# A change to a kernel

A Trainium2 kernel in Tile. Each change is traced through the code before it is run; then its result is given, and at the end why.

## The inputs

From the reference program:

~~~python
kernel_name = 'mk_macaron_d1_jaxref_r8_867f2d'
_drawn_inputs = setup_inputs
def setup_inputs(seed: int=0):
    np.random.seed(seed)
    _w = jnp.asarray
    def _L0_attn_setup():
        import jax, jax.numpy as jnp
        import numpy as np
        B, L, D = (2, 256, 128)
        H, HD = (16, 64)
        LD = 32
        key = jax.random.key(seed)
        ks = jax.random.split(key, 6)
        s = lambda fan_in: 1.0 / np.sqrt(fan_in)
        x_bld = jax.random.normal(ks[0], (B, L, D), dtype=jnp.float32)
        Wq = jax.random.normal(ks[1], (D, H, HD), dtype=jnp.float32) * s(D)
        Wkv_down = jax.random.normal(ks[2], (D, LD), dtype=jnp.float32) * s(D)
        Wk_up = jax.random.normal(ks[3], (LD, H, HD), dtype=jnp.float32) * s(LD)
        Wv_up = jax.random.normal(ks[4], (LD, H, HD), dtype=jnp.float32) * s(LD)
        Wout = jax.random.normal(ks[5], (H, HD, D), dtype=jnp.float32) * s(H * HD)
        return {'x_bld': x_bld, 'Wq': Wq, 'Wkv_down': Wkv_down, 'Wk_up': Wk_up, 'Wv_up': Wv_up, 'Wout': Wout}
    _L0_attn_in = _L0_attn_setup()
    def _L0_ffn_setup():
        import jax, jax.numpy as jnp
        import numpy as np
        INT4_QMAX = 7.0
        def simulate_quantize_int4(w):
            scale = jnp.max(jnp.abs(w)) / INT4_QMAX
            q = jnp.clip(jnp.round(w / scale), -8.0, 7.0)
            return q * scale
        key = jax.random.key(seed)
        k_x, k_w, k_bias, k_a, k_b = jax.random.split(key, 5)
        d_in, features, rank = (128, 128, 16)
        x = jax.random.normal(k_x, (4, 1024, d_in), dtype=jnp.float32)
        kernel = jax.random.normal(k_w, (d_in, features), dtype=jnp.float32)
        bias = jax.random.normal(k_bias, (features,), dtype=jnp.float32)
        a = jax.random.normal(k_a, (d_in, rank), dtype=jnp.float32) * (1.0 / np.sqrt(d_in))
        b = jax.random.normal(k_b, (rank, features), dtype=jnp.float32) * 0.01
        return {'x': x, 'kernel': kernel, 'bias': bias, 'a': a, 'b': b}
    _L0_ffn_in = _L0_ffn_setup()
    _d = {'L0_attn_x_bld': _L0_attn_in['x_bld'], 'L0_attn_Wq': _L0_attn_in['Wq'], 'L0_attn_Wkv_down': _L0_attn_in['Wkv_down'], 'L0_attn_Wk_up': _L0_attn_in['Wk_up'], 'L0_attn_Wv_up': _L0_attn_in['Wv_up'], 'L0_attn_Wout': _L0_attn_in['Wout'], 'L0_ffn_kernel': _L0_ffn_in['kernel'], 'L0_ffn_bias': _L0_ffn_in['bias'], 'L0_ffn_a': _L0_ffn_in['a'], 'L0_ffn_b': _L0_ffn_in['b']}
    _x0 = _d['L0_attn_x_bld']
    _d['L0_attn_x_bld'] = jax.random.normal(jax.random.fold_in(jax.random.key(seed), 1), (16, 512, 128), dtype=_x0.dtype)
    del _x0
    return _d
def setup_inputs(seed=0):
    import zlib
    import numpy as np
    out = dict(_drawn_inputs(seed))
    spreads = {}
    factors = {'L0_ffn_a': 8.0, 'L0_ffn_b': 8.0}
    for name, (base, spread) in spreads.items():
        noise = np.random.default_rng([zlib.crc32(name.encode()), seed]).standard_normal(out[name].shape)
        drawn = base * np.exp(spread * noise) if base else spread * noise
        out[name] = jnp.asarray(drawn.astype(out[name].dtype))
    for name, factor in factors.items():
        out[name] = (out[name] * factor).astype(out[name].dtype)
    return out
~~~

## The kernel

This version passes the check below. Parts that the changes do not touch are left out, as marked.

~~~python
import math
from collections import deque
from contextlib import ExitStack
import concourse.bass as bass
import concourse.tile as tile
from concourse import bass_isa, mybir
from concourse.bass import ts
from concourse.masks import make_causal_mask, make_identity
from concourse._compat import with_exitstack
F32 = mybir.dt.float32
BF16 = mybir.dt.bfloat16
AF = mybir.ActivationFunctionType
ALU = mybir.AluOpType
AX = mybir.AxisListType
PSUM = bass.MemoryType.PSUM
P = 128
EPS = 1e-5
MASK = -1e30
ROUND = 12582912.0
@with_exitstack
def macaron_kernel(
    ctx: ExitStack,
# ... lines 23 to 34 left out
):
    nc = tc.nc
    B, L, D = x.shape
    LD = wkv.shape[1]
    R = ffn_b.shape[0]
    HD = 64
    H = wq_t.shape[0] // HD
    NT = L // P
    NW = H * HD // P
    HG = P // LD
    NG = H // HG
    assert D == P and NT * P == L and L <= 512 and HG == 4 and H % HG == 0
    scale = HD**-0.5
    assert scale == 0.125
    const = ctx.enter_context(tc.tile_pool(name="const", bufs=1))
    small = ctx.enter_context(tc.tile_pool(name="small", bufs=6))
    io = ctx.enter_context(tc.tile_pool(name="io", bufs=3))
    act2 = ctx.enter_context(tc.tile_pool(name="act2", bufs=2))
    probs = ctx.enter_context(tc.tile_pool(name="probs", bufs=2))
    dram = ctx.enter_context(tc.tile_pool(name="dram", bufs=4, space=bass.MemoryType.DRAM))
    ps_t = ctx.enter_context(tc.tile_pool(name="ps_t", bufs=4, space=PSUM))
    ps_s = ctx.enter_context(tc.tile_pool(name="ps_s", bufs=2, space=PSUM))
    def bank(name):
        return ps_t.tile([P, 512], F32, tag="tx", name=name)
    def two_banks(name):
        return ps_s.tile([P, 2, 512], F32, tag="sx", name=name)
    between = deque()
    def take(name):
        return between.popleft()(name) if between else bank(name)
    ctx.enter_context(tc.manual_schedule())
    nc.scalar.preload_act_table_set("natural_log_exp_and_others")
    def load_x(b):
        x_sb = io.tile([P, NT, D], F32, tag="x", name=f"x_{b}")
        nc.sync.dma_start(x_sb, x[b].rearrange("(t p) d -> p t d", p=P))
        return x_sb
    def load_blocks(src, name):
        z = act2.tile([P, L // LD, LD], F32, tag=f"z_{name[0]}", name=f"z_{name}", bufs=2 if name[0] == "a" else 1)
        for j in range(HG):
            nc.sync.dma_start(
                z[ts(j, LD), :, :], src.rearrange("(n r) d -> r n d", r=LD)[:, :, ts(j, LD)]
            )
        return z
    xs, zs = {0: load_x(0)}, {0: None}
    w_sb = const.tile([P, D], F32, tag="w_sb", name="w_sb")
    nc.scalar.dma_start(w_sb, ffn_w)
    a_sb = const.tile([R, D], F32, tag="a_sb", name="a_sb")
    nc.scalar.dma_start(a_sb, ffn_a_t)
    b_sb = const.tile([R, D], F32, tag="b_sb", name="b_sb")
    nc.scalar.dma_start(b_sb, ffn_b)
    bias_sb = const.tile([P, D], F32, tag="bias_sb", name="bias_sb")
    nc.scalar.dma_start(bias_sb, ffn_bias.partition_broadcast(P))
    wkv_sb = const.tile([P, LD], F32, tag="wkv_sb", name="wkv_sb")
    nc.scalar.dma_start(wkv_sb, wkv)
    def load_heads(src, n, name):
        t = const.tile([P, NW, n], F32, tag=name, name=name)
        nc.sync.dma_start(t, src.rearrange("(t p) n -> p t n", p=P))
        return t
    wq_sb = load_heads(wq_t, D, "wq_sb")
    wk_sb = load_heads(wk_t, LD, "wk_sb")
    xs[1] = load_x(1)
    zs[1] = load_blocks(x[1], "a1")
    wv_sb = load_heads(wv_t, LD, "wv_sb")
    wo_sb = load_heads(wout, D, "wo_sb")
    ident = const.tile([P, P], F32, tag="ident", name="ident")
    make_identity(nc, ident)
    ones_f = const.tile([P, P], F32, tag="ones_f", name="ones_f")
    nc.vector.memset(ones_f, 1.0)
    terms = []
    for k in range(2):
        t3 = const.tile([P, NT, P], BF16, tag=f"terms{k}", name=f"terms{k}")
        nc.vector.memset(t3, 0.0)
        terms.append(t3)
    ones_u = const.tile([P, 2, P], BF16, tag="ones_u", name="ones_u")
    eps = const.tile([P, 1], F32, tag="eps", name="eps")
    nc.vector.memset(eps, EPS)
    centre = const.tile([P, P], F32, tag="centre", name="centre")
    nc.vector.tensor_scalar(centre, ident, -1.0 / D, None, ALU.add)
    ident_b = const.tile([P, P], BF16, tag="ident_b", name="ident_b")
    nc.vector.tensor_copy(ident_b, ident)
    eye_b = const.tile([P, LD], BF16, tag="eye_b", name="eye_b")
    for h in range(HG):
        rows = slice(h * LD, (h + 1) * LD)
        nc.vector.tensor_copy(eye_b[rows, :], ident[rows, ts(h, LD)])
    eye2_b = const.tile([P, 2, LD], BF16, tag="eye2_b", name="eye2_b")
    for k in range(2):
        nc.vector.tensor_copy(eye2_b[:, k, :], eye_b)
    for u in range(2):
        pick = const.tile([P, 1], F32, tag=f"pick{u}", name=f"pick{u}")
        nc.vector.tensor_reduce(pick, ident.rearrange("p (h c) -> p c h", c=LD)[:, 3 * u : 3 * u + 3, :], AX.XY, ALU.max)
        nc.vector.tensor_scalar(ones_u[:, u, :], ones_f, pick, None, ALU.mult)
    mask_w = const.tile([P, NT, P], BF16, tag="mask_w", name="mask_w")
    nc.gpsimd.memset(mask_w, 0.0)
    def masks():
        for h in range(HG):
            rows = slice(h * LD, (h + 1) * LD)
            nc.gpsimd.affine_select(
                mask_w[rows, :, :], mask_w[rows, :, :], pattern=[[-LD, NT], [1, P]],
                compare_op=ALU.is_ge, fill=MASK, base=0, channel_multiplier=-1,
            )
    def keep_clock(n):
        idle = bank("idle")
        for _ in range(n):
            nc.tensor.matmul(idle[:, :P], lhsT=ident, rhs=ident, start=True, stop=True)
    def split(v, n, name):
        c = const.tile([P, n], F32, tag=f"{name}_c", name=f"{name}_c")
        hi = const.tile([P, n], F32, tag=f"{name}_hi", name=f"{name}_hi")
        lo = const.tile([P, n], F32, tag=f"{name}_lo", name=f"{name}_lo")
        nc.vector.tensor_scalar(c, v, 4097.0, None, ALU.mult)
        nc.vector.tensor_tensor(hi, c, v, ALU.subtract)
        nc.vector.tensor_tensor(hi, c, hi, ALU.subtract)
        nc.vector.tensor_tensor(lo, v, hi, ALU.subtract)
        return hi, lo
    def divisor(den, name):
        rden = const.tile([P, 1], F32, tag=f"{name}_r", name=f"{name}_r")
        nc.vector.reciprocal(rden, den)
        nden = const.tile([P, 1], F32, tag=f"{name}_n", name=f"{name}_n")
        nc.vector.tensor_scalar(nden, den, -1.0, None, ALU.mult)
        return (rden, *split(nden, 1, f"{name}_sd"))
    def divide(num, den, n, name):
        rden, d_hi, d_lo = den
        q = const.tile([P, n], F32, tag=f"{name}_q", name=f"{name}_q")
        nc.vector.tensor_scalar(q, num, rden, None, ALU.mult)
        q_hi, q_lo = split(q, n, f"{name}_sq")
        rest = const.tile([P, n], F32, tag=f"{name}_e", name=f"{name}_e")
        nc.vector.scalar_tensor_tensor(rest, q_hi, d_hi, num, ALU.mult, ALU.add)
        nc.vector.scalar_tensor_tensor(rest, q_hi, d_lo, rest, ALU.mult, ALU.add)
        nc.vector.scalar_tensor_tensor(rest, q_lo, d_hi, rest, ALU.mult, ALU.add)
        nc.vector.scalar_tensor_tensor(rest, q_lo, d_lo, rest, ALU.mult, ALU.add)
        nc.vector.scalar_tensor_tensor(q, rest, rden, q, ALU.mult, ALU.add)
        return q
    seven = const.tile([P, 1], F32, tag="seven", name="seven")
    nc.vector.memset(seven, 7.0)
    seven = divisor(seven, "qs")
    w_eff = const.tile([P, D], F32, tag="w_eff", name="w_eff")
    def largest_of_rows():
        wmax = const.tile([P, 1], F32, tag="wmax", name="wmax")
        nc.vector.tensor_reduce(wmax, w_sb, AX.X, ALU.max, apply_absolute_value=True)
        return wmax
    def largest_weight(wmax):
        tp = take("wmax_t")
        nc.tensor.transpose(tp[:1, :P], wmax, ident)
        top = const.tile([1, 1], F32, tag="wtop", name="wtop")
        nc.vector.tensor_reduce(top, tp[:1, :P], AX.X, ALU.max)
        row = const.tile([1, P], F32, tag="wrow", name="wrow")
        nc.vector.tensor_scalar(row, ones_f[:1, :], top, None, ALU.mult)
        tp = take("wrow_t")
        nc.tensor.transpose(tp[:, :1], row, ident[:1, :1])
        wmax_all = const.tile([P, 1], F32, tag="wmax_all", name="wmax_all")
        nc.vector.tensor_copy(wmax_all, tp[:, :1])
        return wmax_all
    def quantised(qscale, ab):
        quant = divide(w_sb, divisor(qscale, "qw"), D, "qw")
        nc.vector.tensor_scalar(quant, quant, ROUND, -ROUND, ALU.add, ALU.add)
        nc.vector.tensor_scalar(quant, quant, 7.0, -8.0, ALU.min, ALU.max)
        nc.vector.tensor_scalar(quant, quant, qscale, None, ALU.mult)
        nc.vector.tensor_tensor(w_eff, ab[:, :D], quant, ALU.add)
        nc.vector.tensor_scalar(w_eff, w_eff, 0.5, None, ALU.mult)
    w_mid = const.tile([P, D], F32, tag="w_mid", name="w_mid")
    def centred():
        mid = take("w_mid_ps")
        nc.tensor.matmul(mid[:, :D], lhsT=centre, rhs=w_eff, start=True, stop=True)
        nc.vector.tensor_copy(w_mid, mid[:, :D])
    wqk = const.tile([P, NW, 2, LD], F32, tag="wqk", name="wqk")
    wqk_flat = wqk.rearrange("p t r c -> p (t r c)")
    wqk_raw = act2.tile([P, L], F32, tag="osb", name="wqk_raw", bufs=4)[:, : NW * 2 * LD].rearrange(
        "p (t r c) -> p t r c", r=2, c=LD)
    wqk_ps = two_banks("wqk_ps")
    def query_weights():
        for t in range(NW):
            for r in range(2):
                rows = slice(r * HD, (r + 1) * HD)
                nc.tensor.matmul(
                    wqk_ps[:, r, ts(t, LD)], lhsT=wq_sb[rows, t, :], rhs=wk_sb[rows, t, :],
                    start=True, stop=True,
                )
    def query_weights_out():
        for r in range(2):
            nc.scalar.activation(
                wqk_raw[:, :, r, :], wqk_ps[:, r, : NW * LD].rearrange("p (t c) -> p t c", c=LD), AF.Copy, scale=scale
            )
    def centred_query_weights():
        mid = bank("wqk_mid")
        product(mid, centre, wqk_raw.rearrange("p t r c -> p (t r c)"))
        nc.scalar.copy(wqk_flat, mid)
    wvo = const.tile([P, NG, D], F32, tag="wvo", name="wvo")
    def value_weights():
        for r in range(2):
            rows = slice(r * HD, (r + 1) * HD)
            acc = take(f"wvo_ps{r}")
            for g in range(NG):
                for j in range(r, HG, 2):
                    nc.tensor.matmul(
                        acc[ts(j, LD), ts(g, D)], lhsT=wv_sb[rows, (g * HG + j) // 2, :],
                        rhs=wo_sb[rows, (g * HG + j) // 2, :], start=True, stop=True,
                    )
            for j in range(r, HG, 2):
                nc.vector.tensor_copy(
                    wvo[ts(j, LD), :, :], acc[ts(j, LD), : NG * D].rearrange("p (g d) -> p g d", d=D)
                )
            yield
    wkv4 = const.tile([P, HG, LD], F32, tag="wkv4", name="wkv4")
    wkv4_flat = wkv4.rearrange("p j c -> p (j c)")
    def latent_weights():
        mid = bank("wkv_mid")[:, :LD]
        nc.tensor.matmul(mid, lhsT=centre, rhs=wkv_sb, start=True, stop=True)
        nc.scalar.copy(wkv4, mid.unsqueeze(1).to_broadcast([P, HG, LD]))
    bias_bc = bias_sb.unsqueeze(1).to_broadcast([P, NT, D])
    COLUMNS = {"c": 0, "b": NT, "a": 2 * NT}
    def ln_tile(name):
        return {
            "name": name,
            "stats": small.tile([P, 3 * NT, nc.vector.BN_STATS_DIM], F32, tag="stats", name=f"st_{name}", bufs=4),
            "mv": small.tile([P, 3 * NT, 2], F32, tag="mv", name=f"mv_{name}", bufs=4),
            "y": small.tile([P, 3 * NT], F32, tag="y", name=f"y_{name}", bufs=4),
            "e": small.tile([P, 3 * NT], F32, tag="e", name=f"e_{name}", bufs=4),
            "r": small.tile([P, 3 * NT], F32, tag="r", name=f"r_{name}", bufs=4),
        }
    def ln_stats(src, ln, what, blocks):
        c = COLUMNS[what]
        for t in blocks:
            nc.vector.bn_stats(ln["stats"][:, c + t, :], src[:, t, :])
        for t in blocks:
            nc.vector.bn_aggr(ln["mv"][:, c + t, :], ln["stats"][:, c + t, :])
    def columns(ln, whats):
        c = [COLUMNS[w] for w in whats]
        cols = slice(min(c), max(c) + NT)
        return [ln[k][:, cols] for k in ("y", "e", "r")] + [ln["mv"][:, cols, 1]]
    def ln_rstd(ln, whats):
        y, _, _, var = columns(ln, whats)
        nc.scalar.activation(y, var, AF.Ln, bias=eps)
        nc.scalar.activation(y, y, AF.Exp, scale=-0.5)
    def ln_newton(ln, whats):
        y, e, r, var = columns(ln, whats)
        nc.vector.scalar_tensor_tensor(e, var, EPS, y, ALU.add, ALU.mult)
        nc.vector.scalar_tensor_tensor(e, e, -0.5, y, ALU.mult, ALU.mult)
        nc.vector.scalar_tensor_tensor(r, e, 1.5, y, ALU.add, ALU.mult)
    def rstd(ln, what, t):
        return ln["r"][:, COLUMNS[what] + t : COLUMNS[what] + t + 1]
    def ln_scale(src, name, ln):
        xn = act2.tile([P, NT, D], F32, tag="xn", name=f"xn_{name}")
        for t in range(NT):
            nc.scalar.activation(xn[:, t, :], src[:, t, :], AF.Copy, scale=rstd(ln, "b", t))
        return xn
    def by_way_of_dram(src, name):
        there = dram.tile([L, D], F32, tag=f"blocks_{name[0]}", name=f"blocks_{name}", bufs=2)
        nc.sync.dma_start(there.rearrange("(t p) d -> p t d", p=P), src)
        return load_blocks(there, name)
    def turn_blocks(z, name, tag):
        xt = act2.tile([P, L], F32, tag=tag, name=f"{tag}_{name}")
        nc.vector.transpose(xt, z.rearrange("p n c -> p (n c)"))
        return xt
    def turn(src, name, tag):
        tp = take(f"tp_{name}")
        for t in range(NT):
            nc.tensor.transpose(tp[:, ts(t, P)], src[:, t, :], ident)
        xt = act2.tile([P, L], F32, tag=tag, name=f"{tag}_{name}")
        nc.scalar.copy(xt, tp[:, :L])
        return xt
    def with_bias(src, name, engine):
        xb = act2.tile([P, NT, D], F32, tag="xb", name=f"xb_{name}")
        engine.tensor_tensor(xb, src, bias_bc, ALU.add)
        return xb
    def product(dst, w, mv, start=True, stop=True):
        for h in range(HG):
            nc.tensor.matmul(
                dst[ts(h, LD), :], lhsT=w[:, ts(h, LD)], rhs=mv, start=start, stop=stop, skip_group_check=True
            )
    def ffn(xt, ln, xb, name, tag, bufs):
        fp = take(f"fp_{name}").rearrange("p (t d) -> p t d", d=D)
        for t in range(NT):
            product(fp[:, t, :], xt[:, ts(t, P)], w_mid)
        dst = io.tile([P, NT, D], F32, tag=tag, name=f"{tag}_{name}", bufs=bufs)
        for t in range(NT):
            nc.vector.scalar_tensor_tensor(
                dst[:, t, :], fp[:, t, :], rstd(ln, name[0], t), xb[:, t, :], ALU.mult, ALU.add
            )
        return dst
    lns = {}
    def ln_of(what, b):
        w = b + {"c": 2, "b": -2, "a": -3}[what]
        if w not in lns:
            lns[w] = ln_tile(f"w{w}")
        return lns[w]
    def normalised(w):
        whats = [k for k, b in (("c", w - 2), ("b", w + 2), ("a", w + 3)) if 0 <= b < (B - 2 if k == "c" else B)]
        if not whats:
            return
        ln_rstd(lns[w], whats)
        yield
        ln_newton(lns[w], whats)
        yield
    def front(b, st):
        x_sb, z = xs.pop(b), zs.pop(b)
        na, nb = f"a{b}", f"b{b}"
        la = ln_of("a", b) if b > 2 else early["a", b]
        lb = ln_of("b", b) if b > 1 else early["b", b]
        if 0 < b < B - 1:
            xs[b + 1] = load_x(b + 1)
            zs[b + 1] = load_blocks(x[b + 1], f"a{b + 1}")
        ln_stats(x_sb, la, "a", (0, 1))
        yield
        ln_stats(x_sb, la, "a", (2, 3))
        yield
        if b == 0:
            xt = turn(x_sb, na, "xt_a")
            yield
        xb = with_bias(x_sb, na, nc.gpsimd if b > 1 else nc.vector)
        yield
        if b:
            xt = turn_blocks(z, na, "xt_a")
            yield
        x1 = st["x1"] = ffn(xt, la, xb, na, "x1", 5)
        yield
        ln_stats(x1, lb, "b", (0, 1))
        yield
        ln_stats(x1, lb, "b", (2, 3))
        yield
        xn = ln_scale(x1, nb, lb)
        if b:
            z = by_way_of_dram(xn, nb)
        yield
        xnt = turn_blocks(z, nb, "xnt_b") if b else turn(xn, nb, "xnt_b")
        yield
        mp = take(f"kt_ps_{b}")
        product(mp[:, :L], wkv4_flat, xnt)
        kt = st["kt"] = act2.tile([P, L], F32, tag="kt", name=f"kt_{b}", bufs=3)
        nc.vector.tensor_copy(kt, mp[:, :L])
        def query(g):
            mp = take(f"qt_ps_{b}_{g}")
            product(mp, wqk_flat[:, ts(g, P)], xnt)
            if g % 2 == 0:
                st["qt", g] = act2.tile([P, 2, L], F32, tag="qt", name=f"qt_{b}_{g}", bufs=4)
            nc.scalar.copy(st["qt", g - g % 2][:, g % 2, :], mp)
        yield
        query(0)
        yield
        query(1)
        yield
        query(2)
        yield
        query(3)
        yield
        mp = take(f"lat_ps_{b}")[:, : NT * LD].rearrange("p (t c) -> p t c", c=LD)
        for t in range(NT):
            nc.tensor.transpose(mp[:, t, :], kt[:LD, ts(t, P)], ident[:LD, :LD])
        lat = st["lat"] = act2.tile([P, NT, LD], F32, tag="lat", name=f"lat_{b}", bufs=3)
        nc.vector.tensor_copy(lat, mp)
        yield
    FRONT_STEPS = (-31, -30.5, -28, -21, -19.25, -16, -16, -13, -9, -3.25, -2, -1, 3, 4, 5.75)
    SECOND_STEPS = (-9.5, -8.5, -7, -4, -3.25, -2, -1, 3, 4, 5.75)
    THIRD_STEPS = (-18.5, -18.5, -18, -17.5, -17.25, -16, -16) + FRONT_STEPS[7:]
    FOURTH_STEPS = (-27, -26, -25) + FRONT_STEPS[3:]
    TAIL_STEPS = (1.75, 2.5, 2.75, 3.5, 7, 7, 7.75)
    NORMALISED_STEPS = (5, 6)
    def tail(b, st, late=False):
        x2 = io.tile([P, NT, D], F32, tag="x2", name=f"x2_{b}")
        nm = f"c{b}"
        ln = ln_tile(nm) if late else ln_of("c", b)
        for half in (0, 1):
            yp = take(f"yp_{b}_{half}")[:, : 2 * D]
            for t in (0, 1):
                for g in range(NG):
                    product(yp[:, ts(t, D)], st["ot"][:, g, ts(2 * half + t, P)], wvo[:, g, :],
                            t == 0 and g == 0, g == NG - 1)
            nc.vector.tensor_tensor(
                x2[:, ts(half, 2), :], yp.rearrange("p (t d) -> p t d", d=D), st["x1"][:, ts(half, 2), :], ALU.add
            )
            if half and not late:
                z = by_way_of_dram(x2, nm)
            yield
            ln_stats(x2, ln, "c", (2 * half, 2 * half + 1))
            yield
        if late:
            xt = turn(x2, nm, "xt_c")
            yield
            ln_rstd(ln, "c")
            yield
            ln_newton(ln, "c")
        xb = with_bias(x2, nm, nc.gpsimd)
        yield
        if not late:
            xt = turn_blocks(z, nm, "xt_c")
            yield
        x3 = ffn(xt, ln, xb, nm, "x3", 3)
        nc.sync.dma_start(out[b].rearrange("(t p) d -> p t d", p=P), x3)
        yield
    STEP = ((0, 0), (1, 0), (2, 0), (1, 1), (0, 1))
    T_BLOCKS = (((0, 0, 512, 0),), ((3, 384, 128, 0), (1, 128, 384, P)))
    def s_parts(sc, st, g, kind, u, pair, masks_last):
# ... lines 424 to 426 left out
        for s in range(NT):
            for k in range(2):
                rows = ts(2 * pair + k, LD)
                small_.append((diag[:, k, :, ts(s, LD)], mask_w[rows, s, :],
                               eye2_b[rows, : diag.shape[2], :], not masks_last and s == 0, masks_last))
        for i, v, col in (((3, u, 0),), ((2, u, 0), (0, u, 384)), ((1, 0, 0), (1, 1, 256)))[kind]:
            n = (i + 1) * P
            for k in range(2):
                rows = ts(2 * pair + k, LD)
                large.append((sc[:, k, col : col + n], st["qt", g][rows, v, ts(i, P)], st["kt"][rows, :n],
                              masks_last and len(large) < 2, not masks_last))
        return large + small_ if masks_last else small_ + large
    def t_parts(sc, st, g, kind, u, pair, maxima_last=False):
        first = not maxima_last
        small_, large = [], []
        for k in range(2):
            h = 2 * pair + k
            rows = ts(h, LD)
            tx = sc[k]
            if kind < 2:
                for n_, (j, q0, n, col) in enumerate(T_BLOCKS[kind]):
                    small_.append((tx[:, col : col + n], ones_u[h * LD : h * LD + 6, u, :],
                                   st["rows", g][h * LD : h * LD + 6, q0 : q0 + n],
                                   first and n_ == 0, maxima_last))
                    large.append((tx[:, col : col + n], st["kt"][rows, ts(j, P)],
                                  st["qt", g][rows, u, q0 : q0 + n], maxima_last and n_ == 0, first))
            else:
                both = tx.rearrange("p (b u n) -> p u b n", b=2, u=2)
# ... lines 455 to 466 left out
    def probabilities(st, g, kind):
        if ("pt", kind, g) not in st:
            st["pt", kind, g] = probs.tile(
                [P, 4, HG, P], F32, tag=f"pt{kind}", name=f"pt{kind}_{st['b']}_{g}", bufs=1 if kind == 2 else 2
            )
        return st["pt", kind, g]
    def merge(*streams):
        at = [0.0] * len(streams)
        streams = [deque(seq) for seq in streams]
        while any(streams):
            k = min((k for k in range(len(streams)) if streams[k]), key=lambda k: at[k])
            for _ in range(2):
                dst, w, mv, first, last = streams[k].popleft()
                nc.tensor.matmul(dst, lhsT=w, rhs=mv, start=first, stop=last, skip_group_check=True)
            at[k] += math.prod(mv.shape[1:]) * (1 if mv.dtype == BF16 else 4)
    def find_maxima(sx, st, g, kind, u, pair):
        if ("nmax", g) not in st:
            st["nmax", g] = small.tile([P, NT, HG, 2], F32, tag="nmax", name=f"nmax_{st['b']}_{g}")
# ... lines 485 to 495 left out
    def exponentials(tx, st, g, kind, u, pair):
        pt = probabilities(st, g + (u if kind < 2 else 0), kind)
        if isinstance(tx, list):
            for k in range(2):
                nc.scalar.activation(
                    pt[:, :, 2 * pair + k, :], tx[k].rearrange("p (b n) -> p b n", n=P), AF.Exp
                )
        else:
            nc.scalar.activation(
                pt[:, :, ts(pair, 2), :].rearrange("p b k n -> p k b n"),
                tx.rearrange("p k (b n) -> p k b n", n=P), AF.Exp,
            )
    def zeros(st, g, kind, u, heads=slice(0, 4)):
        pt = st["pt", kind, g + (u if kind < 2 else 0)]
        diag = pt[:, : (1 if kind == 0 else 2), heads].rearrange("p b k n -> p (b k) n")
        nc.gpsimd.affine_select(
            diag, diag, pattern=[[0, diag.shape[1]], [1, P]], compare_op=ALU.is_ge,
            fill=0.0, base=0, channel_multiplier=-1,
        )
    def burst(n, s_at, t_at):
# ... lines 516 to 534 left out
        if t_at:
            zeros(*t_at, *t_kind)
    def late_burst(t_at, i, apart=True):
        t_kind = STEP[i]
        name = f"tx_late{i}"
        tt = [[bank(name), bank(name)] if apart else two_banks(name), two_banks(name)]
        merge(*(t_parts([tt[k][:, j, :] for j in range(2)] if k or not apart else tt[k], *t_at, *t_kind, k)
                for k in range(2)))
        for k in range(2):
            exponentials(tt[k], *t_at, *t_kind, k)
            if i == 4:
                zeros(*t_at, *t_kind, ts(k, 2))
        if i < 4:
            zeros(*t_at, *t_kind)
    def maxima(st, g):
        t3 = terms[g // 2 % 2].rearrange("p i (h c) -> p (i h) c", c=LD)
        left = st["nmax", g].rearrange("p i h u -> p (i h) u")
        term = [t3[:, :, r : r + 4 : 3] for r in range(3)]
        rests = [small.tile([P, NT * HG, 2], F32, tag=f"rest{r}", name=f"rest{r}_{st['b']}_{g}") for r in range(2)]
        nc.gpsimd.tensor_copy(term[0], left)
        nc.gpsimd.tensor_tensor(rests[0], left, term[0], ALU.subtract)
        nc.gpsimd.tensor_copy(term[1], rests[0])
        nc.gpsimd.tensor_tensor(rests[1], rests[0], term[1], ALU.subtract)
        nc.gpsimd.tensor_copy(term[2], rests[1])
    def maxima_t(st, g):
        tp = take(f"mt_{st['b']}_{g}")
        for i in range(NT):
            product(tp[:, ts(i, P)], terms[g // 2 % 2][:, i, :], ident_b)
        rows = st["rows", g] = act2.tile([P, L], BF16, tag="rows", name=f"rows_{st['b']}_{g}", bufs=2)
        nc.scalar.copy(rows, tp)
    def add_01(st, g, k):
        if k == 0:
            st["b01", g] = probs.tile([P, 3, HG, P], F32, tag="b01", name=f"b01_{st['b']}_{g}")
        flat = [t.rearrange("p b k n -> p (b k n)")[:, ts(k, 6 * P)] for t in (
            st["b01", g], st["pt", 0, g][:, 1:], st["pt", 1, g][:, 1:])]
        nc.gpsimd.tensor_tensor(*flat, ALU.add)
    def add_2(st, g, u):
        b01 = st["b01", g + u][:, 1]
        nc.gpsimd.tensor_tensor(b01, b01, st["pt", 2, g][:, u], ALU.add)
    def add_23(st, g, u):
        both = st["b23", g + u] = probs.tile([P, HG, P], F32, tag="b23", name=f"b23_{st['b']}_{g + u}")
        nc.gpsimd.tensor_tensor(both, st["pt", 2, g][:, 2 + u], st["pt", 1, g + u][:, 0], ALU.add)
    def blocks(dst, w, tile_, start=False):
        for h in range(HG):
            mv = tile_[:, :, h, :]
            nc.tensor.matmul(
                dst[ts(h, LD), :].rearrange("p (b n) -> p b n", n=P), lhsT=w[h] if isinstance(w, list) else w,
                rhs=mv, start=start, stop=True, skip_group_check=True,
            )
    def of_group(st, g, u):
        return st["pt", 2, g].rearrange("p (b u) k n -> p u b k n", u=2)[:, u]
    def values(st, g, u, o_ps=None):
        keep, o_ps = o_ps is not None, o_ps or take(f"o_{st['b']}_{g + u}")
        p0, p1, lat = st["pt", 0, g + u], st["pt", 1, g + u], st["lat"]
        blocks(o_ps, lat[:, 0, :], p0, start=True)
        blocks(o_ps[:, P:], lat[:, 1, :], p1[:, 1:])
        blocks(o_ps[:, 256:], lat[:, 2, :], of_group(st, g, u))
        blocks(o_ps[:, 384:], lat[:, 3, :], p1[:, :1])
        if not keep:
            st["osb", g + u] = act2.tile([P, L], F32, tag="osb", name=f"osb_{st['b']}_{g + u}", bufs=4)
            nc.scalar.copy(st["osb", g + u], o_ps)
    def sum_products(st, g, u, s_ps):
        g1, w = g + u, ones_f[:, :LD]
        blocks(s_ps[:, :P], w, st["pt", 0, g1][:, :1], start=True)
        blocks(s_ps[:, P:], w, st["b01", g1])
        blocks(s_ps[:, 384:], w, st["b23", g1].unsqueeze(1))
    def sums(st, g, u):
        b, g1 = st["b"], g + u
        s_ps = take(f"s_{b}_{g1}")
        sum_products(st, g, u, s_ps)
        ssb = act2.tile([P, L], F32, tag="ssb", name=f"ssb_{b}_{g1}", bufs=3)
        nc.scalar.copy(ssb, s_ps)
        sums_d = dram.tile([HG, L], F32, tag="sums", name=f"sums_{b}_{g1}")
        for h in range(HG):
            nc.sync.dma_start(sums_d[h : h + 1], ssb[h * LD : h * LD + 1, :])
        st["sums", g1] = small.tile([P, HG * L // P], F32, tag="sum", name=f"sum_{b}_{g1}")
        nc.sync.dma_start(st["sums", g1], sums_d.rearrange("h n -> (h n)").rearrange("(p n) -> p n", p=P))
    def late_outputs(st, g, u, half, bank, keys_0):
        p0, p1 = st["pt", 0, g + u], st["pt", 1, g + u]
        if keys_0:
            parts = [(p0[:, 2 * half : 2 * half + 2], 0, 0)]
        elif half == 0:
            parts = [(p1[:, 1:2], 1, P)]
        else:
            parts = [(p1[:, 2:], 1, 0), (of_group(st, g, u), 2, 0), (p1[:, :1], 3, P)]
        for col in (256, 0):
            for n_, (tile_, j, q) in enumerate(parts):
                blocks(bank[:, col + q : col + q + P * tile_.shape[1]], ones_f[:, :LD] if col else st["lat"][:, j, :],
                       tile_, start=not keys_0 and col > 0 and n_ == 0)
    def divided(dst, out_, sums_):
        rec = act2.tile([P, L], F32, tag="ssb", name="late", bufs=3)[:, : dst.shape[1]]
        nc.vector.reciprocal(rec, sums_)
        nc.vector.tensor_tensor(dst, out_, rec, ALU.mult)
    def turned(st):
        if "ot" not in st:
            st["ot"] = act2.tile([P, NG, L], F32, tag="ot", name=f"ot_{st['b']}")
        return st["ot"]
    def reciprocals(st, g):
        rec = small.tile([P, HG * L // P], F32, tag="rec", name=f"rec_{st['b']}_{g}")
        nc.vector.reciprocal(rec, st["sums", g])
        recs = dram.tile([HG, L], F32, tag="recs", name=f"recs_{st['b']}_{g}")
        nc.sync.dma_start(recs.rearrange("h n -> (h n)").rearrange("(p n) -> p n", p=P), rec)
        rb = st["rb", g] = act2.tile([P, L], F32, tag="rb", name=f"rb_{st['b']}_{g}", bufs=3)
        for h in range(HG):
            nc.sync.dma_start(rb[ts(h, LD), :], recs[h : h + 1, :].partition_broadcast(LD))
    def normalise(st, g):
        nc.gpsimd.tensor_tensor(turned(st)[:, g, :], st["osb", g], st["rb", g], ALU.mult)
    def last_tail(st, yp):
        b = st["b"]
        x2 = io.tile([P, NT, D], F32, tag="x2", name=f"x2_{b}")
        ln = ln_tile(f"c{b}")
        tps = [bank(f"tp_c{b}") for _ in range(2)]
        xt = act2.tile([P, NT, P], F32, tag="xt_c", name=f"xt_c_c{b}")
        fp = bank(f"fp_c{b}").rearrange("p (t d) -> p t d", d=D)
        for u in range(2):
            nc.vector.tensor_tensor(
                x2[:, ts(u, 2), :], yp[u][:, : 2 * D].rearrange("p (t d) -> p t d", d=D), st["x1"][:, ts(u, 2), :], ALU.add
            )
            for t in (2 * u, 2 * u + 1):
                nc.tensor.transpose(tps[u][:, ts(t % 2, P)], x2[:, t, :], ident)
            nc.scalar.copy(xt[:, ts(u, 2), :], tps[u][:, : 2 * P].rearrange("p (t n) -> p t n", n=P))
        ln_stats(x2, ln, "c", range(NT))
        ln_rstd(ln, "c")
        xb = act2.tile([P, NT, D], F32, tag="xb", name=f"xb_c{b}")
        nc.vector.tensor_tensor(xb, x2, bias_bc, ALU.add)
        ln_newton(ln, "c")
        x3 = io.tile([P, NT, D], F32, tag="x3", name=f"x3_c{b}")
        for t in range(NT):
            nc.tensor.matmul(fp[:, t, :], lhsT=xt[:, t, :], rhs=w_mid, start=True, stop=True)
        for u in range(2):
            for t in (2 * u, 2 * u + 1):
                nc.vector.scalar_tensor_tensor(
                    x3[:, t, :], fp[:, t, :], rstd(ln, "c", t), xb[:, t, :], ALU.mult, ALU.add
                )
            queue = nc.scalar if u else nc.sync
            queue.dma_start(out[b].rearrange("(t p) d -> p t d", p=P)[:, ts(u, 2), :], x3[:, ts(u, 2), :])
    states = [{"b": b} for b in range(B)]
    groups = [(states[b], g) for b in range(B) for g in range(0, NG, 2)]
    N = len(groups)
    STEPS = len(STEP)
    LAG = STEPS + 1
    early = {("a", 0): ln_tile("a0"), ("b", 0): ln_tile("b0"), ("a", 1): ln_tile("a1"), ("b", 1): ln_tile("b1")}
    early["a", 2] = early["b", 1]
    first, second = front(0, states[0]), front(1, states[1])
    masks()
    wmax = largest_of_rows()
    next(first)
    next(first)
    ln_rstd(early["a", 0], "a")
    keep_clock(6)
    wmax_all = largest_weight(wmax)
    qscale = divide(wmax_all, seven, 1, "qs")
    next(first)
    query_weights()
    query_weights_out()
    latent_weights()
    centred_query_weights()
    nc.vector.tensor_scalar(bias_sb, bias_sb, 0.5, None, ALU.mult)
    ab = take("ab")
    nc.tensor.matmul(ab[:, :D], lhsT=a_sb, rhs=b_sb, start=True, stop=True)
    quantised(qscale, ab)
    keep_clock(4)
    centred()
    ln_newton(early["a", 0], "a")
    next(first)
    next(first)
    next(first)
    next(first)
    ln_rstd(early["b", 0], "b")
    next(second)
    next(second)
    ln_newton(early["b", 0], "b")
    ln_rstd(early["a", 1], "a")
    keep_clock(14)
    next(first)
    next(second)
    next(second)
    next(first)
    next(first)
    next(first)
    ln_newton(early["a", 1], "a")
    next(second)
    def at(n, lag=0):
        slot = (n - lag) // STEPS
        return groups[slot] if 0 <= slot < N else None
    WINDOW = NG // 2 * STEPS
    todo = {}
    def plan(gen, base, steps):
        for x in steps:
            todo.setdefault(base + x, []).append(gen)
    def parts(when):
        gens = todo.pop(when, ())
        for gen in gens:
            next(gen)
        return bool(gens)
    def second_normalised():
        ln_rstd(early["b", 1], "ba")
        yield
        ln_newton(early["b", 1], "ba")
        yield
    plan(first, 0, (0, 3, 4, 5.75))
    plan(second, WINDOW, SECOND_STEPS)
    plan(second_normalised(), 0, (1.75, 2))
    for w in range(B):
        plan(normalised(w), w * WINDOW, NORMALISED_STEPS)
    for b in range(2, B):
        plan(front(b, states[b]), b * WINDOW, {2: THIRD_STEPS, 3: FOURTH_STEPS}.get(b, FRONT_STEPS))
    for b in range(B - 2):
        plan(tail(b, states[b]), (b + 2) * WINDOW, TAIL_STEPS)
    late_tail = tail(B - 2, states[B - 2], True)
    plan(value_weights(), 0, (12, 13))
    def due(n, k, lag=LAG):
        at_ = at(n, lag + k)
        return at_ if at_ and (n - lag - k) % STEPS == 0 else None
    def turn_maxima(n):
        if due(n, STEPS, 0):
            maxima_t(*due(n, STEPS, 0))
# ... lines 752 to 764 left out
    for n in range(N * STEPS):
# ... lines 766 to 770 left out
        if n >= LAG:
            between.extend((bank, bank, lambda name: two_banks(name)[:, 0, :]))
        parts(n - 0.25)
        for u in range(2):
# ... lines 775 to 779 left out
        if not parts(n) and n < LAG:
            keep_clock(4)
        for u in range(2):
            if due(n, 6 + 2 * u):
# ... lines 784 to 787 left out
    (st, g), (_, gp), (st_p, g_p) = groups[N - 1], groups[N - 2], groups[N - 3]
# ... lines 789 to 798 left out
    sums(st, gp, 1)
    next(late_tail)
    ready_work(n + 3)
    late_burst((st, g), 2)
    reciprocals(st, gp)
    next(late_tail)
    next(late_tail)
    ready_work(n + 4)
# ... lines 807 to 820 left out
    def project(g_, blocks_):
        for t in blocks_:
            product(yp[t // 2][:, ts(t % 2, P)], st["ot"][:, g_, ts(t, P)], wvo[:, g_, :],
                    g_ == 0 and t % 2 == 0, g_ == NG - 1)
# ... lines 825 to 842 left out
):
# ... lines 844 to 846 left out
    def heads_first(w):
        w = np.asarray(w)
        return w.reshape(w.shape[0], -1).T
    wout = np.asarray(L0_attn_Wout)
    bias = np.asarray(L0_ffn_bias)
# ... lines 852 to 865 left out
    for name, a in ins.items():
        a = np.ascontiguousarray(a)
        arrays[f"in_{name}_dram"] = a
        args.append(
            nc.dram_tensor(f"in_{name}_dram", a.shape, mybir.dt.from_np(a.dtype), kind="ExternalInput").ap()
        )
    shape = arrays["in_x_dram"].shape
    args.append(nc.dram_tensor("out_0_dram", shape, F32, kind="ExternalOutput").ap())
# ... lines 874 to 878 left out
~~~

## The check

Each version is built for the chip and then run in the instruction-level simulator with its race detector on. The run must end, and the outputs must be finite and agree with the reference within bounds. A version can fail by a data race, a semaphore race, a deadlock, NaN or inf, wrong values, a read of memory that it has not written, or a refusal by the build. The simulator fills memory that was never written with NaN and refuses most reads of bytes that still belong to an earlier tile. Tile gives a tile its slot at its first write; tiles of one tag take their slots in the order in which the code first writes them, while other ready work may be reordered; a deadlock over slots is found when the kernel is built.

## Change 1, to the kernel above

~~~diff
--- before.py
+++ after.py
@@ -102,26 +102,29 @@
     terms = []
     for k in range(2):
         t3 = const.tile([P, NT, P], BF16, tag=f"terms{k}", name=f"terms{k}")
-        nc.vector.memset(t3, 0.0)
+        nc.gpsimd.memset(t3, 0.0)
         terms.append(t3)
     ones_u = const.tile([P, 2, P], BF16, tag="ones_u", name="ones_u")
     eps = const.tile([P, 1], F32, tag="eps", name="eps")
     nc.vector.memset(eps, EPS)
     centre = const.tile([P, P], F32, tag="centre", name="centre")
-    nc.vector.tensor_scalar(centre, ident, -1.0 / D, None, ALU.add)
+    nc.gpsimd.tensor_scalar(centre, ident, -1.0 / D, None, ALU.add)
     ident_b = const.tile([P, P], BF16, tag="ident_b", name="ident_b")
-    nc.vector.tensor_copy(ident_b, ident)
+    nc.gpsimd.tensor_copy(ident_b, ident)
     eye_b = const.tile([P, LD], BF16, tag="eye_b", name="eye_b")
     for h in range(HG):
         rows = slice(h * LD, (h + 1) * LD)
-        nc.vector.tensor_copy(eye_b[rows, :], ident[rows, ts(h, LD)])
+        nc.gpsimd.tensor_copy(eye_b[rows, :], ident[rows, ts(h, LD)])
     eye2_b = const.tile([P, 2, LD], BF16, tag="eye2_b", name="eye2_b")
     for k in range(2):
-        nc.vector.tensor_copy(eye2_b[:, k, :], eye_b)
-    for u in range(2):
-        pick = const.tile([P, 1], F32, tag=f"pick{u}", name=f"pick{u}")
-        nc.vector.tensor_reduce(pick, ident.rearrange("p (h c) -> p c h", c=LD)[:, 3 * u : 3 * u + 3, :], AX.XY, ALU.max)
-        nc.vector.tensor_scalar(ones_u[:, u, :], ones_f, pick, None, ALU.mult)
+        nc.gpsimd.tensor_copy(eye2_b[:, k, :], eye_b)
+    def picks():
+        for u in range(2):
+            pick = const.tile([P, 1], F32, tag=f"pick{u}", name=f"pick{u}")
+            nc.vector.tensor_reduce(
+                pick, ident.rearrange("p (h c) -> p c h", c=LD)[:, 3 * u : 3 * u + 3, :], AX.XY, ALU.max
+            )
+            nc.vector.tensor_scalar(ones_u[:, u, :], ones_f, pick, None, ALU.mult)
     mask_w = const.tile([P, NT, P], BF16, tag="mask_w", name="mask_w")
     nc.gpsimd.memset(mask_w, 0.0)
     def masks():
@@ -264,7 +267,8 @@
         nc.scalar.activation(y, var, AF.Ln, bias=eps)
         nc.scalar.activation(y, y, AF.Exp, scale=-0.5)
     def ln_newton(ln, whats):
-        y, e, r, var = columns(ln, whats)
+        newton_step(*columns(ln, whats))
+    def newton_step(y, e, r, var):
         nc.vector.scalar_tensor_tensor(e, var, EPS, y, ALU.add, ALU.mult)
         nc.vector.scalar_tensor_tensor(e, e, -0.5, y, ALU.mult, ALU.mult)
         nc.vector.scalar_tensor_tensor(r, e, 1.5, y, ALU.add, ALU.mult)
@@ -323,26 +327,88 @@
         yield
         ln_newton(lns[w], whats)
         yield
+    def first_front(st):
+        la, lb, x_sb, x_t = early["a", 0], early["b", 0], xs.pop(0), st["xt"]
+        xb = with_bias(x_sb, "a0", nc.gpsimd)
+        x1 = st["x1"] = io.tile([P, NT, D], F32, tag="x1", name="x1_a0", bufs=5)
+        xn = act2.tile([P, NT, D], F32, tag="xn", name="xn_b0")
+        xnt = act2.tile([P, L], F32, tag="xnt_b", name="xnt_b_b0")
+        kt = st["kt"] = act2.tile([P, L], F32, tag="kt", name="kt_0", bufs=3)
+        q0 = st["qt", 0] = act2.tile([P, 2, L], F32, tag="qt", name="qt_0_0", bufs=4)
+        cols = [slice(COLUMNS["b"] + 2 * u, COLUMNS["b"] + 2 * u + 2) for u in range(2)]
+        fp = [bank("fp_a0").rearrange("p (t d) -> p t d", d=D) for _ in range(2)]
+        for t in range(NT):
+            product(fp[t // 2][:, t % 2, :], x_t[:, ts(t, P)], w_mid)
+        def rest(u):
+            for t in (2 * u, 2 * u + 1):
+                nc.vector.scalar_tensor_tensor(
+                    x1[:, t, :], fp[u][:, t % 2, :], rstd(la, "a", t), xb[:, t, :], ALU.mult, ALU.add
+                )
+            ln_stats(x1, lb, "b", (2 * u, 2 * u + 1))
+            y, var = lb["y"][:, cols[u]], lb["mv"][:, cols[u], 1]
+            nc.scalar.activation(y, var, AF.Ln, bias=eps)
+            nc.scalar.activation(y, y, AF.Exp, scale=-0.5)
+        def newton(u):
+            newton_step(*(lb[k][:, cols[u]] for k in ("y", "e", "r")), lb["mv"][:, cols[u], 1])
+            for t in (2 * u, 2 * u + 1):
+                nc.scalar.activation(xn[:, t, :], x1[:, t, :], AF.Copy, scale=rstd(lb, "b", t))
+        def turned_half(u):
+            tp = bank("tp_b0")
+            for t in range(2):
+                nc.tensor.transpose(tp[:, ts(t, P)], xn[:, 2 * u + t, :], ident)
+            nc.scalar.copy(xnt[:, ts(u, 256)], tp[:, :256])
+        def keys(u):
+            mp = take("kt_ps_0")[:, :256]
+            product(mp, wkv4_flat, xnt[:, ts(u, 256)])
+            nc.vector.tensor_copy(kt[:, ts(u, 256)], mp)
+            mp = take("qt_ps_0_0")[:, :256]
+            product(mp, wqk_flat[:, :P], xnt[:, ts(u, 256)])
+            nc.scalar.copy(q0[:, 0, ts(u, 256)], mp)
+        rest(0)
+        rest(1)
+        yield
+        newton(0)
+        keep_clock(8)
+        turned_half(0)
+        newton(1)
+        yield
+        keep_clock(2)
+        keys(0)
+        turned_half(1)
+        yield
+        keys(1)
+        yield
+        yield from queries(0, st, xnt, 1)
+    def queries(b, st, xnt, first):
+        for g in range(first, NG):
+            mp = take(f"qt_ps_{b}_{g}")
+            product(mp, wqk_flat[:, ts(g, P)], xnt)
+            if g % 2 == 0:
+                st["qt", g] = act2.tile([P, 2, L], F32, tag="qt", name=f"qt_{b}_{g}", bufs=4)
+            nc.scalar.copy(st["qt", g - g % 2][:, g % 2, :], mp)
+            yield
+        mp = take(f"lat_ps_{b}")[:, : NT * LD].rearrange("p (t c) -> p t c", c=LD)
+        for t in range(NT):
+            nc.tensor.transpose(mp[:, t, :], st["kt"][:LD, ts(t, P)], ident[:LD, :LD])
+        lat = st["lat"] = act2.tile([P, NT, LD], F32, tag="lat", name=f"lat_{b}", bufs=3)
+        nc.vector.tensor_copy(lat, mp)
+        yield
     def front(b, st):
         x_sb, z = xs.pop(b), zs.pop(b)
         na, nb = f"a{b}", f"b{b}"
         la = ln_of("a", b) if b > 2 else early["a", b]
         lb = ln_of("b", b) if b > 1 else early["b", b]
-        if 0 < b < B - 1:
+        if b < B - 1:
             xs[b + 1] = load_x(b + 1)
             zs[b + 1] = load_blocks(x[b + 1], f"a{b + 1}")
         ln_stats(x_sb, la, "a", (0, 1))
         yield
         ln_stats(x_sb, la, "a", (2, 3))
         yield
-        if b == 0:
-            xt = turn(x_sb, na, "xt_a")
-            yield
-        xb = with_bias(x_sb, na, nc.gpsimd if b > 1 else nc.vector)
-        yield
-        if b:
-            xt = turn_blocks(z, na, "xt_a")
-            yield
+        xb = with_bias(x_sb, na, nc.gpsimd)
+        yield
+        xt = turn_blocks(z, na, "xt_a")
+        yield
         x1 = st["x1"] = ffn(xt, la, xb, na, "x1", 5)
         yield
         ln_stats(x1, lb, "b", (0, 1))
@@ -350,40 +416,21 @@
         ln_stats(x1, lb, "b", (2, 3))
         yield
         xn = ln_scale(x1, nb, lb)
-        if b:
+        if b > 1:
             z = by_way_of_dram(xn, nb)
         yield
-        xnt = turn_blocks(z, nb, "xnt_b") if b else turn(xn, nb, "xnt_b")
+        xnt = turn_blocks(z, nb, "xnt_b") if b > 1 else turn(xn, nb, "xnt_b")
         yield
         mp = take(f"kt_ps_{b}")
         product(mp[:, :L], wkv4_flat, xnt)
         kt = st["kt"] = act2.tile([P, L], F32, tag="kt", name=f"kt_{b}", bufs=3)
         nc.vector.tensor_copy(kt, mp[:, :L])
-        def query(g):
-            mp = take(f"qt_ps_{b}_{g}")
-            product(mp, wqk_flat[:, ts(g, P)], xnt)
-            if g % 2 == 0:
-                st["qt", g] = act2.tile([P, 2, L], F32, tag="qt", name=f"qt_{b}_{g}", bufs=4)
-            nc.scalar.copy(st["qt", g - g % 2][:, g % 2, :], mp)
-        yield
-        query(0)
-        yield
-        query(1)
-        yield
-        query(2)
-        yield
-        query(3)
-        yield
-        mp = take(f"lat_ps_{b}")[:, : NT * LD].rearrange("p (t c) -> p t c", c=LD)
-        for t in range(NT):
-            nc.tensor.transpose(mp[:, t, :], kt[:LD, ts(t, P)], ident[:LD, :LD])
-        lat = st["lat"] = act2.tile([P, NT, LD], F32, tag="lat", name=f"lat_{b}", bufs=3)
-        nc.vector.tensor_copy(lat, mp)
-        yield
+        yield
+        yield from queries(b, st, xnt, 0)
     FRONT_STEPS = (-31, -30.5, -28, -21, -19.25, -16, -16, -13, -9, -3.25, -2, -1, 3, 4, 5.75)
-    SECOND_STEPS = (-9.5, -8.5, -7, -4, -3.25, -2, -1, 3, 4, 5.75)
-    THIRD_STEPS = (-18.5, -18.5, -18, -17.5, -17.25, -16, -16) + FRONT_STEPS[7:]
-    FOURTH_STEPS = (-27, -26, -25) + FRONT_STEPS[3:]
+    SECOND_STEPS = (-5, -3.25, -2.25, -2, -1, 3, 4, 5.75)
+    THIRD_STEPS = (-16, -16, -15, -14, -12.25, -12, -11.5, -9, -5) + FRONT_STEPS[9:]
+    FOURTH_STEPS = (-22, -21.5, -20.5, -20) + FRONT_STEPS[4:]
     TAIL_STEPS = (1.75, 2.5, 2.75, 3.5, 7, 7, 7.75)
     NORMALISED_STEPS = (5, 6)
     def tail(b, st, late=False):
@@ -675,44 +722,38 @@
     LAG = STEPS + 1
     early = {("a", 0): ln_tile("a0"), ("b", 0): ln_tile("b0"), ("a", 1): ln_tile("a1"), ("b", 1): ln_tile("b1")}
     early["a", 2] = early["b", 1]
-    first, second = front(0, states[0]), front(1, states[1])
+    first, second = first_front(states[0]), front(1, states[1])
     masks()
     wmax = largest_of_rows()
-    next(first)
-    next(first)
+    ln_stats(xs[0], early["a", 0], "a", range(NT))
     ln_rstd(early["a", 0], "a")
-    keep_clock(6)
+    keep_clock(4)
     wmax_all = largest_weight(wmax)
     qscale = divide(wmax_all, seven, 1, "qs")
-    next(first)
+    ab = bank("ab")
+    nc.tensor.matmul(ab[:, :D], lhsT=a_sb, rhs=b_sb, start=True, stop=True)
+    states[0]["xt"] = turn(xs[0], "a0", "xt_a")
     query_weights()
     query_weights_out()
+    nc.gpsimd.tensor_scalar(bias_sb, bias_sb, 0.5, None, ALU.mult)
+    quantised(qscale, ab)
+    ln_newton(early["a", 0], "a")
     latent_weights()
     centred_query_weights()
-    nc.vector.tensor_scalar(bias_sb, bias_sb, 0.5, None, ALU.mult)
-    ab = take("ab")
-    nc.tensor.matmul(ab[:, :D], lhsT=a_sb, rhs=b_sb, start=True, stop=True)
-    quantised(qscale, ab)
-    keep_clock(4)
     centred()
-    ln_newton(early["a", 0], "a")
     next(first)
-    next(first)
-    next(first)
-    next(first)
-    ln_rstd(early["b", 0], "b")
-    next(second)
-    next(second)
-    ln_newton(early["b", 0], "b")
-    ln_rstd(early["a", 1], "a")
-    keep_clock(14)
     next(first)
     next(second)
     next(second)
-    next(first)
+    ln_rstd(early["a", 1], "a")
+    next(second)
     next(first)
     next(first)
     ln_newton(early["a", 1], "a")
+    next(second)
+    next(second)
+    picks()
+    next(second)
     next(second)
     def at(n, lag=0):
         slot = (n - lag) // STEPS
@@ -733,10 +774,10 @@
         ln_newton(early["b", 1], "ba")
         yield
     plan(first, 0, (0, 3, 4, 5.75))
+    plan(second_normalised(), 0, (4.75, 5))
     plan(second, WINDOW, SECOND_STEPS)
-    plan(second_normalised(), 0, (1.75, 2))
     for w in range(B):
-        plan(normalised(w), w * WINDOW, NORMALISED_STEPS)
+        plan(normalised(w), w * WINDOW, NORMALISED_STEPS if w else (9, 10))
     for b in range(2, B):
         plan(front(b, states[b]), b * WINDOW, {2: THIRD_STEPS, 3: FOURTH_STEPS}.get(b, FRONT_STEPS))
     for b in range(B - 2):
~~~

### Trace

1. Hunks in order.
 - Constants: `terms`, `centre`, `ident_b`, `eye_b` and `eye2_b` move from Vector to GpSimd. `picks()` defers `ones_u`.
 - `newton_step` is split out of `ln_newton`.
 - New `first_front` handles batch 0 by halves, in tags `xb`, `x1`, `xn`, `xnt_b`, `kt`, `qt` and PSUM `tx`. `queries` is split out of `front`.
 - `front`: batch 0 cases go, GpSimd does every bias add, and batch 1 takes `turn` rather than DRAM.
 - SECOND, THIRD and FOURTH step lists change.
 - The prologue is reordered, and `second_normalised` and `normalised(0)` are replanned.

2. Are the GpSimd operands legal? All are SBUF tiles (`ident`, `centre`, `bias_sb`, `eye_b`, `xb`). The Trainium skill's PSUM page bars GpSimd only from PSUM, and none of these is there. `maxima` already does fp32 to bf16 `nc.gpsimd.tensor_copy`. The instruction form `nc.gpsimd.tensor_scalar` with an immediate is new; nothing printed forbids it. Eye rows start at 0, 32, 64 and 96, inside `ident`.

3. Is `ones_u` written before its first read? `picks()` runs before the last two prologue `next(second)`. The reader is `t_parts`, first due at LAG = 6. It fills both u halves from `ones_f` and `ident`, both written earlier.

4. Generator counts. `first_front` yields 4 times, then `queries(0, …, 1)` yields for g = 1, 2, 3 and once for `lat`: 8. The prologue takes 4 and `plan(first, 0, (0, 3, 4, 5.75))` takes 4. `front` yields 10 + 4 + 1 = 15. `second` is advanced 2 + 1 + 2 + 2 = 7 times, plus 8 SECOND_STEPS, which is 15. THIRD is 9 + 6 = 15; FOURTH is 4 + 11 = 15. No generator runs dry.

5. Names. `ln_stats(xs[0], …)` and `turn(xs[0], …)` come before `xs.pop(0)` at the first `next(first)`. `st["xt"]` is set by `states[0]["xt"] = turn(...)` before that. `queries` for g = 1 finds `st["qt", 0]` and writes half 1; `turned_half` and `keys` fill xnt, kt and q0 columns 0-255 and 256-511. `lat` reads `st["kt"]` after both halves.

6. Layernorm order, batches 0 and 1. `ln_newton(early["a", 0])` precedes `rest`, which reads `rstd(la, "a", t)`. `rest(u)` writes mv and y of columns NT+2u and NT+2u+1; `newton(u)` reads the same slice. For batch 1, `ln_rstd` follows the second `next(second)`, and `ln_newton` precedes the fifth, which is `ffn`.

7. `second_normalised` covers "ba" of `early["b", 1]`, which is also `early["a", 2]`. WINDOW = 10. Front 2's a-statistics run at 20 − 16 = 4, twice; rstd is at 4.75 and Newton at 5. Batch 1's `ln_scale` is at 10 − 5 = 5, but `plan(second_normalised(), …)` now stands before `plan(second, …)`, so Newton is first in `todo[5]`. Front 2's `ffn` at 7.75 follows.

8. `normalised(0)` at 9 and 10 needs front 2's b-statistics (8 and 8.5) and front 3's a-statistics (30 − 22 = 8, and 8.5). Front 2's `ln_scale` is at 11 and front 3's `ffn` at 10.75, both after 10. The poll for .5 steps is in a left-out line, but the old THIRD_STEPS already used 1.5. NaN from unwritten columns is not found.

9. PSUM tag `tx`, 4 slots, first written in this order: idle, wmax_t, wrow_t, ab, tp_a0, wkv_mid, wqk_mid, w_mid_ps. `quantised(qscale, ab)`, the reader of ab, is written before `centred()`. Then come two fp, idle and tp_b0; then idle and kt, after `rest(0)` and `rest(1)` read fp; then q and tp_b0. Every reuse comes after its reader. Each product is start and stop in one matmul, so shared banks lose nothing to cleared bits.

10. Other slots. x (3): x3 at step 4 reuses x0; x4 at 8 reuses x1; x5 at 9 reuses x2, last read by the bias add at 5. xb (2): a2 at 5 after a0's read, a3 at 9.5, a4 at 12 after a2's read at 7.75. xn: b2 at 11 reuses b0. xnt_b: b2 at 15 reuses b0, read until step 4. Layernorm tiles (4): w0 at 8 takes a0's slot, w1 at 9 takes b0's. All readers are earlier.

11. z_a (2 slots): a1 slot 0, a2 slot 1, a3 slot 0 (loaded at 4, after batch 1's turn), a4 slot 1 (at 8, after a2's turn at 6), a5 slot 0 at front 4's start, 40 − 31 = 9. Who still reads a3? Front 3's `turn_blocks` is its fourth step, 30 − 20 = 10. So the load of a5 is written one step before the last read of a3. In the old list −21 put that read at 9, ahead of front 4 in the same `todo` entry.

12. Does step 11 close a cycle? The a5 DMAs on sync must wait for a3's transpose on Vector. That transpose needs a3 (loaded earlier on sync) and an `xt_a` slot (a1's, already read). It needs nothing from a5. With engines in written order, sync stalls at a5 while Vector goes on; a cycle would need Vector, between 9 and 10, to wait for a sync DMA written after a5. The printed Vector work there is front 3's and `normalised(0)`'s, and x5 is not read before 12. Front 2's trip through DRAM is at 11. `sums` and `reciprocals` positions are partly left out. Batch 0's group finishes its u = 0 kinds at 8 and its reciprocals would have to come before Vector's step 10 to close a loop. No printed line shows that. Whether `manual_schedule` refuses a slot whose release is written later is builder behaviour and is not settled by the code.

13. Steady state: front 5 loads a6 at 19, front 4 turns a4 at 19, planned earlier, so the order holds. Only a5 is inverted.

14. `turn` for batch 1 at 6.75 does one `take`, from `between` filled at n = 7 before `parts(n - 0.25)`. Its copy out follows at once, so no bank stays held.

15. Weighing: values, names, counts and banks close. The riskiest new access is a5's load into a3's slot; step 12's independence of the transpose from a5 closes it if other ready work may proceed. The forecast is a pass, with a slot deadlock at build as the main alternative.

Verdict before the run: it passes the check (chance of passing: 60 in 100).

### Result

The version passed the check.

## Why change 1 passed

A near version read memory that it had not written, or went out of bounds:

~~~text
RuntimeError: Attempt to read data for sbuf tensor mv_b1_172 (id: 57) accessed memory that's partially uninitialized
~~~

From that version to this one:

~~~diff
--- before.py
+++ after.py
@@ -775,6 +775,6 @@
         yield
     plan(first, 0, (0, 3, 4, 5.75))
+    plan(second_normalised(), 0, (4.75, 5))
     plan(second, WINDOW, SECOND_STEPS)
-    plan(second_normalised(), 0, (4, 5))
     for w in range(B):
         plan(normalised(w), w * WINDOW, NORMALISED_STEPS if w else (9, 10))
~~~

The delicate place is the shared tile: `early["a", 2] = early["b", 1]`, so `ln_rstd(early["b", 1], "ba")` reads columns NT to 3·NT of one `mv`. Batch 1's b-statistics fill the first part in the prologue. Front 2's a-statistics fill the second part, and `THIRD_STEPS` puts both calls at 20 − 16 = 4.

`plan(second_normalised(), 0, (4.75, 5))` runs the logarithm at n = 5 through `parts(n - 0.25)`, after those writes. `todo` runs generators in plan order, so this line, standing before `plan(second, WINDOW, SECOND_STEPS)`, also puts the Newton step at 5 ahead of batch 1's `ln_scale` at 10 − 5 = 5.

The near version planned `(4, 5)`. Front 2 is planned later, so at 4 the logarithm was emitted before its statistics, and the message names `mv_b1` as partially uninitialized. It also stood after `plan(second, ...)`, so at 5 `ln_scale` would have read `r` before Newton wrote it; that second fault is not run, since the first stopped it.

The rule comes from the code (plan order within `todo`) and the message (no read of unwritten bytes). In the kernel before the change, statistics at 20 − 18.5 = 1.5 preceded `(1.75, 2)`.

On a chip. No chip run of this version is shown, and a pass in the simulator leaves that open.

The trace in hindsight. The outcome and its main reason were right. Step 7 decided it: it placed the statistics at 4, the logarithm at 4.75, and Newton first in `todo[5]`, which is the pair of orders the near version broke.

One step slipped without changing the outcome: step 12 says that the printed Vector work between 9 and 10 is front 3's and `normalised(0)`'s, but front 4's a-statistics, at 40 − 31 = 9 and 40 − 30.5 = 9.5, are on Vector too. They read x4, whose load is written at 8, before a5's, so they do not close the loop. No other false step was found. The counts in steps 4, 8, 10, 11 and 13 recompute to the same values.

Step 12 was left open and rested partly on left-out lines and a guess about where `reciprocals` falls. The result settles that a5's load, written at 9 before a3's transpose at 10, neither deadlocks nor is refused by the build. It also settles step 2's doubt about `nc.gpsimd.tensor_scalar` for the build and simulator, and step 8's about polling .5 steps.

To carry over. When planned steps move and two batches share a statistics tile, list for each step value the generators in the order of their `plan` calls, and check that every column a joint read spans is written by an earlier entry.
